# A change to a kernel

A Trainium2 kernel in raw Bass. Each change is traced through the code before it is run; then its result is given, and at the end why.

## The inputs

From the reference program:

~~~python
kernel_name = 'mk_adaln_ffn_d2_seqx_r8_ae1ce8'
~~~

The reference program's inputs, by name, type and shape:

~~~text
x: float32 [64, 32, 512]
cond_128: float32 [64, 128]
fside_S_0: float32 [32]
L0_cond_W0: float32 [128, 128]
L0_cond_b0: float32 [128]
L0_cond_W1: float32 [128, 128]
L0_cond_b1: float32 [128]
L0_cond_W2: float32 [128, 8]
L0_cond_b2: float32 [8]
L0_cond_weight: float32 [8, 32, 32, 1]
L0_cond_bias_k: float32 [8, 32]
L0_ffn_gate_q: int32 [1376, 512]
L0_ffn_gate_scale: float32 [1376]
L0_ffn_gate_A: float32 [512, 32]
L0_ffn_gate_B: float32 [32, 1376]
L0_ffn_up_q: int32 [1376, 512]
L0_ffn_up_scale: float32 [1376]
L0_ffn_up_A: float32 [512, 32]
L0_ffn_up_B: float32 [32, 1376]
L0_ffn_down_q: int32 [512, 1376]
L0_ffn_down_scale: float32 [512]
L0_ffn_down_A: float32 [1376, 32]
L0_ffn_down_B: float32 [32, 512]
L1_cond_weight: float32 [32, 8, 9]
L1_cond_c_weight: float32 [32, 128]
L1_ffn_weight: float32 [512, 512]
~~~

## The kernel

This version passes the check below. Parts that the changes do not touch are left out, as marked.

~~~python
from contextlib import ExitStack
from concourse import mybir
F32 = mybir.dt.float32
F32R = mybir.dt.float32r
BF16 = mybir.dt.bfloat16
I32 = mybir.dt.int32
ACT = mybir.ActivationFunctionType
ALU = mybir.AluOpType
AX_X = mybir.AxisListType.X
P = 128
B, S, H = 64, 32, 512
TOKENS = B * S
I = 1376
R = 32
EXPERTS = 8
TAPS, PAD = 9, 4
CONV_GROUPS = 4
Q_ZERO, Q_STEP, LR_SCALE = 7.5, 0.005, 0.02
FP8_MAX, AMAX_MIN = 448.0, 1e-12
HC = H // P
IC = -(-I // P)
GROUPS = TOKENS // P
GB = P // S
TILE = 512
TILES = TOKENS // TILE
TG = TILE // P
PHASES = H // P
SHIFTS = 3
Q = 2 * GB
CG = S // CONV_GROUPS
STEPS = (1,) + (2,) * (GROUPS // 2 - 1) + (1,)
RING = 8
OUTS = 4
WARM = (4, 2, 1, 6, 1, 2)
LRC = R * I // P
MIX_BANK, BIAS_BANK = 5, 4
FIRST_BANK = (6, 3, 7, MIX_BANK)
EARLY = 6
XT = 4
CONV_AFTER = (3, 3, 2, 8)
CONV_FROM = tuple(sum(CONV_AFTER[:j]) for j in range(TG))
XMAX, WMAX = PHASES * GROUPS, PHASES * GROUPS + 2
W_SPREAD = 5
W_EACH = 3
W_STEPS = 4
ROUND_SCALE, ROUND_MIN = 2.0 ** 20, 1.5 * 2.0 ** 14
COND_WIDTHS = (B, P, P, EXPERTS, 1, 1, EXPERTS)
COND_AT = tuple(sum(COND_WIDTHS[:n]) for n in range(len(COND_WIDTHS)))
COND_COLS = sum(COND_WIDTHS)
OB = P // S
def width(ic):
    return min(P, I - ic * P)
def build(nc, x, cond_pack, cond_w, bias_k, gate_q, up_q, gate_s, up_s,
          lr_a, lr_b, down_q, down_s, down_a, down_b, conv_w, ctx_w, fside, ffn_w,
          batch_mask, ident_in, sel_in, turned, bias_row, lr_b_rows, out):
    with ExitStack() as ctx:
        def sb(name, shape, dt, stack=ctx):
            return stack.enter_context(nc.sbuf_tensor(name, shape, dt))
        def sem(name):
            return ctx.enter_context(nc.semaphore(name))
        ps = ctx.enter_context(nc.psum_tensor("ps", [P, 8, 512], F32))
        x_nat = sb("x_nat", [P, GROUPS, H], F32)
        conv_wt = sb("conv_wt", [P, SHIFTS, 2, P], F32R)
        ctx_rhs = sb("ctx_rhs", [P, GB, S], F32R)
        ctx_pick = sb("ctx_pick", [P, GROUPS], F32R)
        stage = sb("stage", [P, 2, H], F32R)
        diag = sb("diag", [P, P], F32)
        ident = sb("ident", [P, P], F32)
        ones = sb("ones", [P, P], F32)
        y_buf = sb("y_buf", [P, 2, H], F32)
        small = sb("small", [P, 10], F32)
        amax = sb("amax", [P, WMAX + HC], F32)
        x1_hi = sb("x1_hi", [P, HC, TILE], F32R)
        x1_lo = sb("x1_lo", [P, HC, TILE], F32R)
        down_w = sb("down_w", [P, IC, H], F32R)
        lr_b4 = sb("lr_b4", [P, 2, I], F32R)
        down_b4 = sb("down_b4", [P, H], F32R)
        lr_a_w = sb("lr_a_w", [P, HC, 2, 2, R], F32R)
        down_a_w = sb("down_a_w", [P, IC, 2, R], F32R)
        down_sb = sb("down_sb", [P, H], F32)
        agg_b = sb("agg_b", [P, TOKENS], F32)
        mix = sb("mix", [P, GROUPS, P], F32)
        a_buf = sb("a_buf", [P, 2, TILE], F32)
        b_buf = sb("b_buf", [P, 2, TILE], F32)
        sel = sb("sel", [P, P], F32R)
        gate_sc = sb("gate_sc", [P, IC], F32)
        up_sc = sb("up_sc", [P, IC], F32)
        pd = sb("pd", [P, TILE], F32R)
        t4d = sb("t4d", [P, TILE], F32R)
        phase1 = ExitStack()
        gate_w = sb("gate_w", [P, HC * I], F32R, phase1)
# ... lines 92 to 112 left out
        stage_ctx_w = sb("stage_ctx_w", [P, S], F32, early)
        used = 4 * (COND_COLS + 2 * B + 3 * EXPERTS + B + 6 + S + S // OB * P + TILE + HC * 2 * R + P
                    + GB + GROUPS + S + S)
        pad_h = sb("pad_h", [P, (4 * IC * TILE - used) // 4 + 32], F32, early)
        stage_lr_b = sb("stage_lr_b", [P, 2, LRC], F32, early)
        lr_b_parts = sb("lr_b_parts", [P, 2, 2, LRC], F32R, early)
        warm_ones = sb("warm_ones", [P, TILE], BF16, early)
        pad_lr = sb("pad_lr", [P, 2 * I + H - 6 * LRC - TILE // 2], F32, early)
        stage_down_b = sb("stage_down_b", [P, H], F32, early)
        stage_down_a = sb("stage_down_a", [P, IC, R], F32, early)
        stage_conv = sb("stage_conv", [P, SHIFTS, P], F32, early)
        early.close()
        cond_sb, w0_sb, w1_sb, w2_sb, b0_sb, b1_sb, b2_sb = (
            cond_in_sb[0:rows, COND_AT[n]:COND_AT[n] + COND_WIDTHS[n]]
            for n, rows in enumerate((P, P, P, P, P, P, B)))
        phase2 = ExitStack()
        t_t = sb("t_t", [P, HC, TOKENS], F32, phase2)
        xt_own = [sb(f"xt{n}", [P, Q, P + 2], F32R, phase2) for n in range(2)]
        pad_2 = sb("pad_2", [P, 2 * HC * I - HC * TOKENS - 2 * Q * (P + 2)], F32, phase2)
        v16 = sb("v16", [P, 2, 2 * H], BF16, phase2)
        m16 = sb("m16", [P, 2, 2 * H], BF16, phase2)
        v_plus = sb("v_plus", [P, 2, 2 * H], F32, phase2)
        q_fp8 = sb("q_fp8", [P, 2, 2 * H], BF16, phase2)
        o_buf = sb("o_buf", [P, OUTS, 2 * H], F32, phase2)
        phase2.close()
        xt = [t[:] for t in xt_own] + [
            t[:].rearrange("p c t -> p (c t)")[:, 0:Q * (P + 2)].rearrange("p (q n) -> p q n", q=Q)
            for t in (x1_hi, x1_lo)]
        w_max, w_inv, x_max, x_inv, w_scale, w_round, x_scale, x_round, out_scale, out_inv = (
            small[:, n:n + 1] for n in range(10))
        conv_part = b_buf
        ffn_f = mix[:].rearrange("p g q -> p (g q)")
        ffn_q = agg_b[:, 0:TOKENS // 2].bitcast(BF16)
        w_abs16 = agg_b[:, TOKENS // 2:TOKENS // 2 + H // 2].bitcast(BF16)
        w_m16 = agg_b[:, TOKENS // 2 + H // 2:TOKENS // 2 + H].bitcast(BF16)
        w_plus = agg_b[:, TOKENS // 2 + H:TOKENS // 2 + 2 * H]
        cond_in = sem("cond_in")
        mixw_in = sem("mixw_in")
        sel_w_in = sem("sel_w_in")
        x_in = [sem(f"x_in{t}") for t in range(TILES)]
        lr_in = sem("lr_in")
        lrb_in = sem("lrb_in")
        lrb_stored, lrb_laid = sem("lrb_stored"), sem("lrb_laid")
        scale_in = sem("scale_in")
        down_in = sem("down_in")
        conv_in = sem("conv_in")
        q_in = [sem(f"q_in{n}") for n in range(RING)]
        ffn_in = sem("ffn_in")
        out_done = [sem(f"out_done{n}") for n in range(OUTS)]
        const_set = sem("const_set")
        mix_zero = sem("mix_zero")
        h0_mm, h0_act = sem("h0_mm"), sem("h0_act")
        h1_mm, h1_act = sem("h1_mm"), sem("h1_act")
        logit_mm = sem("logit_mm")
        soft = sem("soft")
        exp_done = sem("exp_done")
        att_tr = sem("att_tr")
        att_ready = sem("att_ready")
        mix_mm = sem("mix_mm")
        mix_ready, mix_saved, mix_rest = sem("mix_ready"), sem("mix_saved"), sem("mix_rest")
        aggb_mm, aggb_ready = sem("aggb_mm"), sem("aggb_ready")
        row_mm, row_ready, row_stored, row_in = sem("row_mm"), sem("row_ready"), sem("row_stored"), sem("row_in")
        ctx_mm, ctx_sum, ctx_full = sem("ctx_mm"), sem("ctx_sum"), sem("ctx_full")
        ctx_hi, ctx_ready = sem("ctx_hi"), sem("ctx_ready")
        q_ready = sem("q_ready")
        scale_ready = sem("scale_ready")
        lra_hi, lra_ready = sem("lra_hi"), sem("lra_ready")
        lrb_hi, lrb_ready = sem("lrb_hi"), sem("lrb_ready")
        down_hi, down_ready = sem("down_hi"), sem("down_ready")
        conv_hi, conv_ready = sem("conv_hi"), sem("conv_ready")
        cond_mm = sem("cond_mm")
        xs_ready = sem("xs_ready")
        x1_hi_ready, x1_lo_ready = sem("x1_hi_ready"), sem("x1_lo_ready")
        p_mm, p_hi_ready, p_lo_ready = sem("p_mm"), sem("p_hi_ready"), sem("p_lo_ready")
        sel_mm, t4_hi_ready, t4_lo_ready = sem("sel_mm"), sem("t4_hi_ready"), sem("t4_lo_ready")
        q_mm, l_mm = sem("q_mm"), sem("l_mm")
        ag_ready, au_ready = sem("ag_ready"), sem("au_ready")
        g_ready, u_ready = sem("g_ready"), sem("u_ready")
        silu_ready, h_ready = sem("silu_ready"), sem("h_ready")
        h_hi_ready, h_lo_ready = sem("h_hi_ready"), sem("h_lo_ready")
        down_mm = sem("down_mm")
        pd_mm, pd_hi_ready, pd_lo_ready = sem("pd_mm"), sem("pd_hi_ready"), sem("pd_lo_ready")
        seld_mm = sem("seld_mm")
        t4d_hi_ready, t4d_lo_ready = sem("t4d_hi_ready"), sem("t4d_lo_ready")
        down_l_mm = sem("down_l_mm")
        yq_ready, y_ready, x2_ready = sem("yq_ready"), sem("y_ready"), sem("x2_ready")
        stage_hi_ready, stage_lo_ready = sem("stage_hi_ready"), sem("stage_lo_ready")
        stored = sem("stored")
        xt_in = [sem(f"xt_in{n}") for n in range(XT)]
        xt_zero = sem("xt_zero")
        conv_mm, part_out, z_ready = sem("conv_mm"), sem("part_out"), sem("z_ready")
        amax_ready = sem("amax_ready")
        wmax, w_diag, w_row_mm, w_steps = sem("wmax"), sem("w_diag"), sem("w_row_mm"), sem("w_steps")
        xmax, x_diag, x_row_mm, x_steps = sem("xmax"), sem("x_diag"), sem("x_row_mm"), sem("x_steps")
        x_scale_ready = sem("x_scale_ready")
        v_ready, m_ready = sem("v_ready"), sem("m_ready")
        w_abs = sem("w_abs")
        wq_step = sem("wq_step")
        wmax_part = sem("wmax_part")
        v_plus_ready = sem("v_plus_ready")
        q_fp8_ready = sem("q_fp8_ready")
        ffn_mm, o_act, o_dve = sem("ffn_mm"), sem("o_act"), sem("o_dve")
        slots = [("gate", ic) if m == 0 else ("up", ic) for ic in range(IC) for m in range(2)]
        slots += [("down", ic) for ic in range(IC)]
        def slot_width(n):
            kind, ic = slots[n]
            return H if kind == "down" else HC * width(ic)
        def slot(n):
            return x_nat[:, GROUPS - RING + n % RING, 0:slot_width(n)].bitcast(I32)
        def slot_dram(n):
            kind, ic = slots[n]
            a = {"gate": gate_q, "up": up_q, "down": down_q}[kind]
            return a[:, H * ic:H * ic + slot_width(n)]
        def slot_weights(n):
            kind, ic = slots[n]
            w = {"gate": gate_w[:], "up": up_w[:], "down": down_w[:].rearrange("p c n -> p (c n)")}[kind]
            return w[:, H * ic:H * ic + slot_width(n)]
        def bank(ic, n):
            return 4 * (ic % 2) + n
        split_buf = [a_buf[:, 1, :], b_buf[:, 1, :], a_buf[:, 0, :], b_buf[:, 0, :]]
        pa = [h_hi[:, IC - 2, :], h_lo[:, IC - 2, :]]
        high_rows, low_rows = (slice(0, 64), slice(64, P)), (slice(64, P), slice(0, 64))
        t4 = [h_hi[:, IC - 1, :], h_lo[:, IC - 1, :]]
        steps = [(sum(STEPS[:n]), k) for n, k in enumerate(STEPS)]
        def by_chunk(ap, k):
            return ap[:, 0:k * H].rearrange("p (c q) -> p c q", c=HC)
        def conv_out(g, part):
            banks = ps[:, 2 * (g % 2):2 * (g % 2) + 2, :].rearrange("p k (b m n) -> p (k b) m n", b=2, m=2)
            return banks[:, :, part, :]
        def fused(g):
            return g % 4 != 3
        def evicted_before(g, by_act):
            return sum(fused(e) == by_act for e in range(g))
        def wait_evicted(engine, g):
            if fused(g):
                engine.wait_ge(o_act, evicted_before(g + 1, True))
            else:
                engine.wait_ge(o_dve, evicted_before(g + 1, False))
        def wait_o_free(engine, n, g):
            if n >= OUTS and g == steps[n][0]:
                engine.wait_ge(out_done[n % OUTS], 16 * (n // OUTS))
        def o_rows(n, g):
            j = g - steps[n][0]
            return o_buf[:, n % OUTS, j * H:(j + 1) * H]
        def plain(ap):
            return ap.bitcast(F32)
        def x_tile(dram, t):
            return dram[t * TILE:(t + 1) * TILE, :].rearrange("(g p) h -> p g h", p=P)
        def mix_cells(src, q, b, g0, g1):
            cells = src[q * S:(q + 1) * S, :].rearrange("p (o g b) -> p b g o", g=GROUPS, b=GB)[:, b, g0:g1]
            blocks = mix[b * S:(b + 1) * S, g0:g1, b * S:(b + 1) * S].rearrange("p g (o q) -> p q g o", q=OB)[:, q]
            return blocks, cells
        mix_kept = plain(stage[:, 0, :])
# ... lines 266 to 268 left out
        def _(sp):
# ... lines 270 to 274 left out
            def load_slot(n):
                if n >= RING:
                    sp.wait_ge(q_ready, n - RING + 1)
                sp.dma_start(slot(n), slot_dram(n)).then_inc(q_in[n % RING], 16)
            sp.dma_start(stage_lr_b[:].rearrange("p m n -> p (m n)"), lr_b).then_inc(lrb_in, 16)
            load_slot(0)
            sp.dma_start(x_nat[:, 0:TG, :], x_tile(x, 0)).then_inc(x_in[0], 16)
            for n in range(1, 4):
                load_slot(n)
# ... lines 284 to 291 left out
            sp.wait_ge(lrb_stored, 16)
            for half in range(2):
                sp.dma_start(plain(lr_b4[half * 2 * R:(half + 1) * 2 * R]),
                             lr_b_rows.rearrange("m v r n -> (v r) m n")).then_inc(lrb_laid, 16)
            for n in range(6, RING):
# ... lines 297 to 305 left out
            for n in range(RING, 2 * IC):
                load_slot(n)
            sp.dma_start(x_nat[:, TG:2 * TG, :], x_tile(x, 1)).then_inc(x_in[1], 16)
            for n in range(2 * IC, 3 * IC):
                load_slot(n)
            sp.wait_ge(q_ready, 3 * IC)
            for t in range(2, TILES):
                sp.dma_start(x_nat[:, t * TG:(t + 1) * TG, :], x_tile(x, t)).then_inc(x_in[t], 16)
            def store(g):
                sp.wait_ge(stage_hi_ready, g + 1)
                sp.wait_ge(stage_lo_ready, g + 1)
                sp.dma_start(turned[g].rearrange("m p h -> p m h"), plain(stage[:])).then_inc(stored, 16)
            def load(g):
                sp.wait_ge(stored, 16 * (g + 1))
                if g < XT:
                    sp.wait_ge(q_mm, 2 * TILES * IC)
                    sp.wait_ge(xt_zero, XT)
                else:
                    sp.wait_ge(conv_mm, g - XT + 1)
                sp.dma_start(plain(xt[g % XT][:, :, 1:P + 1]),
                             turned[g].rearrange("m (b c) (k n) -> (c k) (m b) n", b=GB, n=P)
                             ).then_inc(xt_in[g % XT], 16)
            for g in range((TILES - 1) * TG):
                if g == (TILES - 1) * TG - 1:
                    sp.wait_ge(cond_mm, TILES * HC)
                    sp.dma_start(ffn_f, ffn_w).then_inc(ffn_in, 16)
                store(g)
            for g in range(XT):
                load(g)
            for j in range(TG):
                for g in range(CONV_FROM[j] + XT, min(CONV_FROM[j] + CONV_AFTER[j] + XT, GROUPS)):
                    if j == TG - 1 and g == GROUPS - 3:
                        store(GROUPS - 1)
                    load(g)
                if j < TG - 1:
                    store((TILES - 1) * TG + j)
            for n, (g, k) in enumerate(steps):
                for e in range(g, g + k):
                    wait_evicted(sp, e)
                sp.dma_start(out[g * P:(g + k) * P, :].rearrange("(k p) h -> p k h", p=P),
                             o_buf[:, n % OUTS, 0:k * H].rearrange("p (k h) -> p k h", k=k)
                             ).then_inc(out_done[n % OUTS], 16)
            for n in range(OUTS):
                sp.wait_ge(out_done[n], 16 * len(range(n, len(steps), OUTS)))
        @block.tensor
        def _(pe):
            mm = nc.tensor.matmul
            def keep_clock(n):
                for _ in range(n):
                    mm(ps[:, 7, :], warm_ones[:, 0:P], warm_ones[:], start=True, stop=True)
            pe.wait_ge(const_set, 2)
            keep_clock(WARM[0])
            pe.wait_ge(cond_in, 16)
            mm(ps[:, 0, 0:B], w0_sb, cond_sb, start=True, stop=True).then_inc(h0_mm, 1)
            keep_clock(WARM[1])
            pe.wait_ge(h0_act, 1)
            mm(ps[:, 1, 0:B], w1_sb, h0[:], start=True, stop=True).then_inc(h1_mm, 1)
            keep_clock(WARM[2])
            pe.wait_ge(h1_act, 1)
            mm(ps[0:B, 2, 0:EXPERTS], h1[:], w2_sb, start=True, stop=True).then_inc(logit_mm, 1)
            keep_clock(WARM[3])
            pe.wait_ge(soft, 4)
            pe.wait_ge(lr_in, 2 * 16)
            nc.tensor.transpose(ps[0:EXPERTS, 3, 0:B], att[:], ident[0:B, 0:B]).then_inc(att_tr, 1)
            pe.wait_ge(att_ready, 1)
            pe.wait_ge(mixw_in, 2 * 16)
            for o in range(S // OB):
                last = mm(ps[:, MIX_BANK, o * B:(o + 1) * B], cond_w_sb[:, o, :], att_t[:], start=True, stop=True)
            last.then_inc(mix_mm, 1)
            keep_clock(WARM[4])
            pe.wait_ge(att_ready, 2)
            mm(ps[:, BIAS_BANK, :], ones[0:EXPERTS, :], att_bias[:].rearrange("k b s -> k (b s)"),
               start=True, stop=True).then_inc(aggb_mm, 1)
            mm(ps[0:B, 2, 0:S], att_t[:], bias_k_sb[:], start=True, stop=True).then_inc(row_mm, 1)
            def condition(t):
                pe.wait_ge(x_in[t], 16)
                for c in range(HC):
                    to = FIRST_BANK[c] if t == 0 else c
                    if to == MIX_BANK:
                        pe.wait_ge(mix_saved, 1)
                    for g in range(t * TG, (t + 1) * TG):
                        last = mm(ps[:, to, (g % TG) * P:(g % TG + 1) * P], x_nat[:, g, c * P:(c + 1) * P],
                                  mix[:, g, :], start=True, stop=True)
                    last.then_inc(cond_mm, 1)
            def down_repeat(t):
                pe.wait_ge(pd_hi_ready, t + 1)
                pe.wait_ge(pd_lo_ready, t + 1)
                mm(ps[:, 7, :], sel[:], pd[:], start=True, stop=True).then_inc(seld_mm, 1)
            def down_low_rank(t, j):
                if j == 0:
                    pe.wait_ge(t4d_hi_ready, t + 1)
                    pe.wait_ge(t4d_lo_ready, t + 1)
                mm(ps[:, 6 + j % 2, :], t4d[:, j * P:(j + 1) * P], down_b4[:],
                   start=True, stop=True).then_inc(down_l_mm, 1)
            def down(t, j):
                if j == 0:
                    pe.wait_ge(u_ready, t * IC + IC - 1)
                    if t == 0:
                        pe.wait_ge(down_ready, 1)
                if j >= 2:
                    pe.wait_ge(y_ready, t * TG + j - 1)
                for ic in range(IC):
                    k = width(ic)
                    if j == 0:
                        pe.wait_ge(h_lo_ready, t * IC + ic + 1)
                        if t == 0:
                            pe.wait_ge(q_ready, 2 * IC + ic + 1)
                    if j == 1 and ic == 3:
                        down_repeat(t)
                    if j == 1 and ic == 8:
                        down_low_rank(t, 0)
                    for part in (h_hi, h_lo):
                        first, end = ic == 0 and part is h_hi, ic == IC - 1 and part is h_lo
                        if j == 0:
                            low = mm(ps[0:2 * R, 6, :], down_a_w[0:k, ic].rearrange("p m r -> p (m r)"),
                                     part[0:k, ic, :], start=first, stop=end)
                        last = mm(ps[:, 4 + j % 2, :], part[0:k, ic, j * P:(j + 1) * P], down_w[0:k, ic, :],
                                  start=first, stop=end)
                if j == 0:
                    low.then_inc(pd_mm, 1)
                last.then_inc(down_mm, 1)
                if j > 0:
                    down_low_rank(t, j)
            def quantised_chunk(t, ic, m, c):
                if t == 0 and c == 0:
                    pe.wait_ge(q_ready, 2 * ic + m + 1)
                w = (gate_w, up_w)[m]
                k = width(ic)
                for part in (x1_hi, x1_lo):
                    last = mm(ps[0:k, bank(ic, 2 * m), :], w[:, H * ic + c * k:H * ic + (c + 1) * k],
                              part[:, c, :], start=c == 0 and part is x1_hi, stop=c == HC - 1 and part is x1_lo)
                if c == HC - 1:
                    last.then_inc(q_mm, 1)
            def quantised(t, ic, m):
                for c in range(HC):
                    quantised_chunk(t, ic, m, c)
            def low_rank(t, ic, m):
                mm(ps[0:width(ic), bank(ic, 2 * m + 1), :], lr_b4[:, m, ic * P:ic * P + width(ic)], t4[m],
                   start=True, stop=True).then_inc(l_mm, 1)
            def spread(diagonal, to, mm_sem):
                pe.wait_ge(diagonal, 1)
                mm(ps[:, to, 0:P], ones[:], diag[:], start=True, stop=True).then_inc(mm_sem, 1)
            def convolve(g):
                pe.wait_ge(xt_in[g % XT], 16 * (g // XT + 1))
                if g == 0:
                    pe.wait_ge(conv_ready, 1)
                    pe.wait_ge(ctx_ready, 2)
                    pe.wait_ge(u_ready, TILES * IC)
                if g >= 2:
                    pe.wait_ge(z_ready, g - 1)
                for b in range(GB):
                    bank_out = ps[:, 2 * (g % 2) + b // 2, :].rearrange("p (b n) -> p b n", b=2)
                    for k in range(SHIFTS):
                        for m in range(2):
                            mm(bank_out[:, b % 2, :], xt[g % XT][:, m * GB + b, k:k + P],
                               conv_wt[:, k].rearrange("p m n -> p (m n)"),
                               start=b % 2 == 0 and k == 0 and m == 0, stop=False)
                    if b % 2 == 1:
                        last = mm(bank_out[:, :, 0:P].rearrange("p b (f o) -> p b f o", f=PHASES),
                                  ctx_pick[:, g:g + 1].to_broadcast([P, P]),
                                  ctx_rhs[:, b - 1:b + 1].unsqueeze(2).to_broadcast([P, 2, PHASES, S]),
                                  start=False, stop=True)
                last.then_inc(conv_mm, 1)
            keep_clock(WARM[5])
            pe.wait_ge(mix_ready, 2)
            condition(0)
            def context():
                pe.wait_ge(conv_in, 4 * 16)
                for m in range(2):
                    last = mm(ps[m * B:(m + 1) * B, 3, 0:S], cond_sb, stage_ctx_w[:], start=True, stop=True)
                last.then_inc(ctx_mm, 1)
            for t in range(TILES):
                if t == 0:
# ... lines 479 to 481 left out
                for c in range(HC):
                    pe.wait_ge(x1_hi_ready, t * HC + c + 1)
                    pe.wait_ge(x1_lo_ready, t * HC + c + 1)
                    for part in (x1_hi, x1_lo):
                        last = mm(ps[:, bank(0, 1), :], lr_a_w[:, c].rearrange("p m v r -> p (m v r)"),
                                  part[:, c, :], start=c == 0 and part is x1_hi,
                                  stop=c == HC - 1 and part is x1_lo)
                    if c == HC - 1:
                        last.then_inc(p_mm, 1)
                    if t == 0:
                        quantised_chunk(0, 0, 0, c)
                        quantised_chunk(0, 0, 1, c)
                        quantised_chunk(0, 1, 0, c)
                if t == 0:
                    quantised(0, 1, 1)
                    context()
                else:
                    quantised(t, 0, 0)
                    quantised(t, 0, 1)
# ... lines 501 to 504 left out
                for m in range(2):
                    mm(ps[:, bank(1, 2 * m + 1), :], sel[:], pa[m], start=True, stop=True).then_inc(sel_mm, 1)
                if t == 0:
                    pe.wait_ge(ag_ready, 1)
# ... lines 509 to 541 left out
            def add_input(g):
                if g >= 8:
                    wait_evicted(pe, g - 8)
                mm(ps[:, g % 8, :], diag[:], x_nat[:, g, :], start=True, stop=False)
            pe.wait_ge(x_scale_ready, 6)
            pe.wait_ge(x2_ready, GROUPS)
            if fused(0):
                add_input(0)
            for n, (g0, k) in enumerate(steps):
                pe.wait_ge(q_fp8_ready, n + 1)
                for g in range(g0, g0 + k):
                    if not fused(g) and g >= 8:
                        wait_evicted(pe, g - 8)
                    for c in range(HC):
                        last = mm(ps[:, g % 8, :], by_chunk(q_fp8[:, n % 2], k)[:, c, (g - g0) * P:(g - g0 + 1) * P],
                                  ffn_q[:, c * H:(c + 1) * H], start=c == 0 and not fused(g), stop=c == HC - 1)
                    last.then_inc(ffn_mm, 1)
                for g in range(g0 + k, min(g0 + k + 2, GROUPS)):
                    if n + 1 < len(steps) and g < steps[n + 1][0] + steps[n + 1][1] and fused(g):
                        add_input(g)
        @block.scalar
        def _(act):
            copy, activation = ACT.Copy, nc.scalar.activation
            def load_table(n, func):
                activation(stat[:, 3 + n:4 + n], ones[0:B, 0:1], func)
# ... lines 567 to 583 left out
            for q in range(2, OB):
                for b in range(GB):
                    last = activation(*mix_cells(ps[:, MIX_BANK, :], q, b, 0, TG), copy)
            last.then_inc(mix_ready, 1)
            def split_high(t, c):
                act.wait_ge(xs_ready, t * HC + c + 1)
                activation(x1_hi[:, c, :], split_buf[c], copy).then_inc(x1_hi_ready, 1)
            def split_mixed(t):
                for c in range(HC):
                    split_high(t, c)
            def x_a_high(t):
                act.wait_ge(p_mm, t + 1)
                for m, rows in enumerate(high_rows):
                    activation(pa[m][rows], ps[rows, bank(0, 1), :], copy, scale=LR_SCALE).then_inc(p_hi_ready, 1)
            act.wait_ge(aggb_mm, 1)
            activation(agg_b[:, 0:TILE], ps[:, BIAS_BANK, :], copy).then_inc(aggb_ready, 1)
            act.wait_ge(mix_ready, 2)
            activation(mix_kept, ps[:, MIX_BANK, :], copy).then_inc(mix_saved, 1)
            split_mixed(0)
            act.wait_ge(sel_w_in, 16)
            activation(sel[:], stage_sel[:], copy)
            x_a_high(0)
            def spread_rest(q):
                act.wait_ge(mix_saved, 1)
                for b in range(GB):
                    activation(*mix_cells(mix_kept, q, b, TG, GROUPS), copy).then_inc(mix_rest, 1)
            def down_weights_high():
                act.wait_ge(down_in, 3 * 16)
                activation(down_a_w[:, :, 0, :], stage_down_a[:], copy).then_inc(down_hi, 1)
                activation(down_b4[:], stage_down_b[:], copy).then_inc(down_hi, 1)
            def repeated_high(t):
                for m in range(2):
                    act.wait_ge(sel_mm, 2 * t + m + 1)
                    activation(t4[m], ps[:, bank(1, 2 * m + 1), :], copy).then_inc(t4_hi_ready, 1)
            def convolution_high():
                act.wait_ge(conv_in, 4 * 16)
                activation(conv_wt[:, :, 0, :], stage_conv[:], copy).then_inc(conv_hi, 1)
                activation(ctx_pick[:], stage_mask[:, GB:], copy).then_inc(ctx_ready, 1)
                act.wait_ge(ctx_full, 1)
                activation(ctx_rhs[:].rearrange("p b o -> p (b o)"), y_buf[:, 1, 0:P], copy).then_inc(ctx_hi, 1)
            def down_parts_high(t):
                act.wait_ge(pd_mm, t + 1)
                activation(pd[0:2 * R, :], ps[0:2 * R, 6, :], copy, scale=LR_SCALE).then_inc(pd_hi_ready, 1)
            def down_high(t):
                act.wait_ge(seld_mm, t + 1)
                activation(t4d[:], ps[:, 7, :], copy).then_inc(t4d_hi_ready, 1)
            def h_high(t, ic):
                n = t * IC + ic
                act.wait_ge(h_ready, n + 1)
                k = width(ic)
                activation(h_hi[0:k, ic, :], a_buf[0:k, ic % 2, :], copy).then_inc(h_hi_ready, 1)
            def stage_high(g):
                act.wait_ge(x2_ready, g + 1)
                if g > 0:
                    act.wait_ge(stored, 16 * g)
                activation(stage[:, 0, :], x_nat[:, g, :], copy).then_inc(stage_hi_ready, 1)
            def conv_low(g):
                act.wait_ge(conv_mm, g + 1)
                if g == 0:
                    act.wait_ge(h_ready, TILES * IC)
                if g >= 2:
                    act.wait_ge(z_ready, g - 1)
                activation(conv_part[:, g % 2, :].rearrange("p (b n) -> p b n", b=GB), conv_out(g, 1),
                           copy).then_inc(part_out, 1)
            for t in range(TILES):
                if t > 0:
                    x_a_high(t)
                else:
                    act.wait_ge(scale_ready, 2)
                for ic in range(IC):
# ... lines 654 to 677 left out
                    if t == TILES - 1 and W_SPREAD <= ic < W_SPREAD + HC:
                        c = ic - W_SPREAD
                        if c == 0:
                            act.wait_ge(w_steps, 5)
                        else:
                            act.wait_ge(wq_step, (c - 1) * W_STEPS + 1)
                        activation(w_abs16, ffn_f[:, c * H:(c + 1) * H], ACT.Abs,
# ... lines 685 to 704 left out
            def magnitude(n, g, k):
                if n >= 2:
                    act.wait_ge(m_ready, n - 1)
                activation(by_chunk(v16[:, n % 2], k), t_t[:, :, g * P:(g + k) * P], ACT.Abs,
                           scale=x_round).then_inc(v_ready, 1)
            def evict(n, g0, k):
                for g in range(g0, g0 + k):
                    wait_o_free(act, n, g)
                    if fused(g):
                        act.wait_ge(ffn_mm, g + 1)
                        activation(o_rows(n, g), ps[:, g % 8, :], copy, scale=out_scale).then_inc(o_act, 1)
# ... lines 716 to 721 left out
                magnitude(n, *step)
            for n in range(len(steps) - 4, len(steps)):
                evict(n, *steps[n])
        @block.gpsimd
        def _(pool):
            nc.gpsimd.memset(mix[:], 0.0).then_inc(mix_zero, 1)
            pool.wait_ge(row_ready, 1)
            nc.gpsimd.dma_start(bias_row, row_sb).then_inc(row_stored, 16)
            pool.wait_ge(row_stored, 16)
            nc.gpsimd.dma_start(agg_b[:, TILE:], bias_row.rearrange("b o -> (b o)")[TILE:].partition_broadcast(P)
                                ).then_inc(row_in, 16)
            def stage_low(g):
                pool.wait_ge(stage_hi_ready, g + 1)
                nc.gpsimd.tensor_tensor(stage[:, 1, :], x_nat[:, g, :], plain(stage[:, 0, :]),
                                        ALU.subtract).then_inc(stage_lo_ready, 1)
            for t in range(TILES):
                for ic in range(IC):
                    n = t * IC + ic
                    k = width(ic)
                    pool.wait_ge(h_hi_ready, n + 1)
                    nc.gpsimd.tensor_tensor(h_lo[0:k, ic, :], a_buf[0:k, ic % 2, :], plain(h_hi[0:k, ic, :]),
                                            ALU.subtract).then_inc(h_lo_ready, 1)
                    if ic == 3 and t > 0:
                        stage_low(t * TG - 1)
                for j in range(TG if t + 1 < TILES else TG - 1):
                    n = t * TG + j
                    pool.wait_ge(y_ready, n + 1)
                    nc.gpsimd.tensor_tensor(x_nat[:, n, :], y_buf[:, j % 2, :], x_nat[:, n, :],
                                            ALU.add).then_inc(x2_ready, 1)
                    if j < TG - 1:
                        stage_low(n)
        @block.vector
        def _(dve):
            v = nc.vector
            v.memset(ones[:], 1.0).then_inc(const_set, 1)
            v.memset(warm_ones[:], 1.0).then_inc(const_set, 1)
            dve.wait_ge(cond_in, 16)
            dve.wait_ge(logit_mm, 1)
            v.tensor_tensor(logits[:], ps[0:B, 2, 0:EXPERTS], b2_sb, ALU.add).then_inc(soft, 1)
            dve.wait_ge(soft, 1)
            v.tensor_reduce(stat[:, 0:1], logits[:], AX_X, ALU.max, negate=True).then_inc(soft, 1)
            dve.wait_ge(exp_done, 1)
            v.reciprocal(stat[:, 2:3], stat[:, 1:2]).then_inc(soft, 1)
            dve.wait_ge(soft, 3)
            v.tensor_scalar(att[:], probs[:], stat[:, 2:3], None, ALU.mult).then_inc(soft, 1)
            dve.wait_ge(att_tr, 1)
            v.tensor_copy(att_t[:], ps[0:EXPERTS, 3, 0:B]).then_inc(att_ready, 1)
            dve.wait_ge(att_ready, 1)
            dve.wait_ge(mixw_in, 2 * 16)
            first = TILE // S
            v.tensor_tensor(att_bias[:], att_t[:, 0:first].unsqueeze(2).to_broadcast([EXPERTS, first, S]),
                            bias_k_sb[:].unsqueeze(1).to_broadcast([EXPERTS, first, S]),
                            ALU.mult).then_inc(att_ready, 1)
            dve.wait_ge(lra_hi, 1)
            v.tensor_tensor(lr_a_w[:, :, :, 1, :], stage_lr_a[:], plain(lr_a_w[:, :, :, 0, :]),
                            ALU.subtract).then_inc(lra_ready, 1)
            dve.wait_ge(lrb_hi, 1)
            v.tensor_tensor(lr_b_parts[:, :, 1, :], stage_lr_b[:], plain(lr_b_parts[:, :, 0, :]),
                            ALU.subtract).then_inc(lrb_ready, 1)
            dve.wait_ge(mix_mm, 1)
            dve.wait_ge(mix_zero, 1)
            for q in range(2):
                for b in range(GB):
                    last = v.tensor_copy(*mix_cells(ps[:, MIX_BANK, :], q, b, 0, TG))
            last.then_inc(mix_ready, 1)
            def convert(n):
                dve.wait_ge(q_in[n % RING], 16 * (n // RING + 1))
                v.tensor_scalar(slot_weights(n), slot(n), Q_ZERO, None, ALU.subtract).then_inc(q_ready, 1)
            def split_mixed(t):
                for c in range(HC):
                    dve.wait_ge(cond_mm, t * HC + c + 1)
                    v.tensor_tensor(split_buf[c], ps[:, FIRST_BANK[c] if t == 0 else c, :], agg_b[:, t * TILE:(t + 1) * TILE],
                                    ALU.add).then_inc(xs_ready, 1)
                    if c == 0 and t == 0:
                        convert(2)
                    if c > 0:
                        split_low(t, c - 1)
                split_low(t, HC - 1)
            def split_low(t, c):
                dve.wait_ge(x1_hi_ready, t * HC + c + 1)
                v.tensor_tensor(x1_lo[:, c, :], split_buf[c], plain(x1_hi[:, c, :]),
                                ALU.subtract).then_inc(x1_lo_ready, 1)
            def x_a_low(t):
                for m in range(2):
                    dve.wait_ge(p_hi_ready, 2 * t + m + 1)
                    v.scalar_tensor_tensor(pa[m][low_rows[m]], ps[high_rows[m], bank(0, 1), :], LR_SCALE,
                                           plain(pa[m][high_rows[m]]), ALU.mult, ALU.subtract).then_inc(p_lo_ready, 1)
            dve.wait_ge(row_mm, 1)
            v.tensor_copy(row_sb, ps[0:B, 2, 0:S]).then_inc(row_ready, 1)
            convert(0)
            convert(1)
            dve.wait_ge(aggb_ready, 1)
            split_mixed(0)
            for n in range(3, EARLY):
                convert(n)
            dve.wait_ge(scale_in, 2 * 16)
            v.tensor_scalar(gate_sc[:], gate_sc[:], Q_STEP, None, ALU.mult).then_inc(scale_ready, 1)
            v.tensor_scalar(up_sc[:], up_sc[:], Q_STEP, None, ALU.mult).then_inc(scale_ready, 1)
            x_a_low(0)
            dve.wait_ge(conv_in, 4 * 16)
            dve.wait_ge(ctx_mm, 1)
            v.tensor_tensor(y_buf[:, 0, 0:S], ps[:, 3, 0:S], stage_side[:], ALU.add).then_inc(ctx_sum, 1)
            dve.wait_ge(ctx_sum, 1)
            v.tensor_tensor(y_buf[:, 1, 0:P].rearrange("p (b o) -> p b o", b=GB),
                            y_buf[:, 0, 0:S].unsqueeze(1).to_broadcast([P, GB, S]),
                            stage_mask[:, 0:GB].unsqueeze(2).to_broadcast([P, GB, S]), ALU.mult).then_inc(ctx_full, 1)
            def down_a_low():
                dve.wait_ge(down_hi, 1)
                v.tensor_tensor(down_a_w[:, :, 1, :], stage_down_a[:], plain(down_a_w[:, :, 0, :]), ALU.subtract)
                dve.wait_ge(down_in, 3 * 16)
                v.tensor_scalar(down_sb[:], down_sb[:], Q_STEP, None, ALU.mult)
            def down_b_low():
                dve.wait_ge(down_hi, 2)
                for q in (1, 3):
                    rows = slice(q * S, (q + 1) * S)
                    last = v.tensor_tensor(down_b4[rows, :], stage_down_b[rows, :], plain(down_b4[rows, :]),
                                           ALU.subtract)
                last.then_inc(down_ready, 1)
            def convolution_low():
                dve.wait_ge(conv_hi, 1)
                v.tensor_tensor(conv_wt[:, :, 1, :], stage_conv[:], plain(conv_wt[:, :, 0, :]),
                                ALU.subtract).then_inc(conv_ready, 1)
                dve.wait_ge(ctx_hi, 1)
                low = ctx_rhs[B:P].rearrange("p b o -> p (b o)")
                v.tensor_tensor(low, y_buf[B:P, 1, 0:P], plain(low), ALU.subtract).then_inc(ctx_ready, 1)
            def down_scaled(t, j):
                n = t * TG + j
                dve.wait_ge(down_mm, n + 1)
                if n >= 2:
                    dve.wait_ge(x2_ready, n - 1)
                v.tensor_tensor(y_buf[:, j % 2, :], ps[:, 4 + j % 2, :], down_sb[:], ALU.mult).then_inc(yq_ready, 1)
            def down_parts_low(t):
                dve.wait_ge(pd_hi_ready, t + 1)
                v.scalar_tensor_tensor(pd[2 * R:P, :], ps[0:2 * R, 6, :], LR_SCALE, plain(pd[0:2 * R, :]), ALU.mult,
                                       ALU.subtract).then_inc(pd_lo_ready, 1)
            def down_low(t):
                dve.wait_ge(t4d_hi_ready, t + 1)
                v.tensor_tensor(t4d[64:P, :], ps[64:P, 7, :], plain(t4d[64:P, :]), ALU.subtract).then_inc(
                    t4d_lo_ready, 1)
            def down_sum(t, j):
                n = t * TG + j
                dve.wait_ge(down_l_mm, n + 1)
                dve.wait_ge(yq_ready, n + 1)
                v.tensor_tensor(y_buf[:, j % 2, :], ps[:, 6 + j % 2, :], y_buf[:, j % 2, :],
                                ALU.add).then_inc(y_ready, 1)
            def diagonal(col, largest, done):
                dve.wait_ge(largest, 1)
                v.tensor_scalar(diag[:], ident[:], amax[:, col:col + 1], None, ALU.mult).then_inc(done, 1)
            def scale_from(row_mm, at, largest, inverse, steps_done):
                dve.wait_ge(row_mm, 1)
                v.tensor_reduce(largest, ps[:, at, 0:P], AX_X, ALU.max).then_inc(steps_done, 1)
                dve.wait_ge(steps_done, 1)
                v.tensor_scalar(largest, largest, AMAX_MIN, None, ALU.max).then_inc(steps_done, 1)
                dve.wait_ge(steps_done, 2)
                v.reciprocal(inverse, largest).then_inc(steps_done, 1)
                dve.wait_ge(steps_done, 3)
            def weight_max(c):
                dve.wait_ge(ffn_in, 16)
                v.tensor_reduce(amax[:, WMAX + c:WMAX + c + 1], ffn_f[:, c * H:(c + 1) * H], AX_X, ALU.max,
                                apply_absolute_value=True).then_inc(wmax_part, 1)
            def weight_largest():
                dve.wait_ge(wmax_part, HC)
                v.tensor_reduce(amax[:, XMAX + 1:XMAX + 2], amax[:, WMAX:WMAX + HC], AX_X, ALU.max).then_inc(wmax, 1)
                diagonal(XMAX + 1, wmax, w_diag)
            def weight_scale():
                scale_from(w_row_mm, bank(W_SPREAD, 1), w_max, w_inv, w_steps)
                v.tensor_scalar(w_scale, w_inv, FP8_MAX, None, ALU.mult).then_inc(w_steps, 1)
                v.tensor_scalar(w_round, w_inv, FP8_MAX, ROUND_SCALE, ALU.mult,
                                ALU.mult).then_inc(w_steps, 1)
                dve.wait_ge(w_steps, 5)
            def round_weight(n):
# ... lines 893 to 901 left out
                elif n % W_STEPS == 2:
                    v.tensor_tensor(w_m16, w_plus, w_m16, ALU.subtract).then_inc(wq_step, 1)
                else:
                    v.tensor_scalar(ffn_q[:, c * H:(c + 1) * H], w_m16, FP8_MAX, -FP8_MAX, ALU.min,
                                    ALU.max).then_inc(wq_step, 1)
            def conv_sum(g):
                dve.wait_ge(part_out, g + 1)
                if g == 0:
                    dve.wait_ge(q_mm, 2 * TILES * IC)
                v.tensor_tensor(t_t[:, :, g * P:(g + 1) * P].rearrange("p f (b o) -> p b f o", b=GB),
                                conv_out(g, 0).rearrange("p b (f o) -> p b f o", f=PHASES),
                                conv_part[:, g % 2, :].rearrange("p (b f o) -> p b f o", b=GB, f=PHASES),
                                ALU.add).then_inc(z_ready, 1)
                dve.wait_ge(z_ready, g + 1)
                v.tensor_reduce(amax[:, PHASES * g:PHASES * (g + 1)], t_t[:, :, g * P:(g + 1) * P], AX_X, ALU.max,
                                apply_absolute_value=True).then_inc(amax_ready, 1)
            for t in range(TILES):
                if t > 0:
# ... lines 920 to 961 left out
                if t == TILES - 1:
                    dve.wait_ge(q_mm, 2 * TILES * IC)
                    for n in range(XT):
                        for at in (0, P + 1):
                            last = v.memset(plain(xt[n][:, :, at:at + 1]), 0.0)
                        last.then_inc(xt_zero, 1)
                down_parts_low(t)
                for j in range(TG):
# ... lines 970 to 984 left out
            dve.wait_ge(y_ready, n + 1)
            v.tensor_tensor(x_nat[:, n, :], y_buf[:, n % 2, :], x_nat[:, n, :], ALU.add).then_inc(x2_ready, 1)
            dve.wait_ge(stage_hi_ready, n + 1)
            v.tensor_tensor(stage[:, 1, :], x_nat[:, n, :], plain(stage[:, 0, :]),
                            ALU.subtract).then_inc(stage_lo_ready, 1)
            for g in range(CONV_FROM[-1], GROUPS):
# ... lines 991 to 1006 left out
            def round_from(n, g, k):
                dve.wait_ge(v_ready, n + 1)
                if n >= 2:
                    dve.wait_ge(q_fp8_ready, n - 1)
                v.tensor_scalar(m16[:, n % 2, 0:k * H], v16[:, n % 2, 0:k * H], ROUND_MIN, None,
                                ALU.max).then_inc(m_ready, 1)
            def add_round(n, g, k):
                dve.wait_ge(m_ready, n + 1)
                v.scalar_tensor_tensor(by_chunk(v_plus[:, n % 2], k), t_t[:, :, g * P:(g + k) * P], x_scale,
                                       by_chunk(m16[:, n % 2], k), ALU.mult, ALU.add).then_inc(v_plus_ready, 1)
            def subtract(n, g, k):
                dve.wait_ge(v_plus_ready, n + 1)
                if n >= 2:
                    dve.wait_ge(ffn_mm, steps[n - 1][0])
                v.tensor_tensor(q_fp8[:, n % 2, 0:k * H], v_plus[:, n % 2, 0:k * H], m16[:, n % 2, 0:k * H],
                                ALU.subtract).then_inc(q_fp8_ready, 1)
            def output(n, g0, k):
                for g in range(g0, g0 + k):
                    wait_o_free(dve, n, g)
                    if not fused(g):
                        dve.wait_ge(ffn_mm, g + 1)
                        v.scalar_tensor_tensor(o_rows(n, g), ps[:, g % 8, :], out_scale, x_nat[:, g, :],
                                               ALU.mult, ALU.add).then_inc(o_dve, 1)
            round_from(0, *steps[0])
# ... lines 1031 to 1039 left out
def kernel(x, cond_128, fside_S_0, L0_cond_W0, L0_cond_b0, L0_cond_W1, L0_cond_b1, L0_cond_W2, L0_cond_b2,
# ... lines 1041 to 1048 left out
    def chunked(w):
        w = a(w).T[order].reshape(HC, P, I)
        return np.concatenate([w[:, :, ic * P:ic * P + width(ic)].transpose(1, 0, 2).reshape(P, -1)
                               for ic in range(IC)], axis=1)
    def by_chunk(w):
        w = a(w)
        w = np.concatenate([w, np.zeros((IC * P - I,) + w.shape[1:], w.dtype)])
        return w.reshape(IC, P, -1).transpose(1, 0, 2).reshape(P, -1)
    def broadcast(w, n):
        return np.broadcast_to(a(w)[None, :], (n, len(w)))
    lr_a = np.stack([a(L0_ffn_gate_A)[order], a(L0_ffn_up_A)[order]], axis=1).reshape(HC, P, 2 * R).transpose(1, 0, 2)
    cond_pack = np.zeros((P, COND_COLS), np.float32)
    for at, w in zip(COND_AT, (a(cond_128).T, a(L0_cond_W0), a(L0_cond_W1), a(L0_cond_W2), a(L0_cond_b0)[:, None],
                               a(L0_cond_b1)[:, None], broadcast(L0_cond_b2, B))):
        cond_pack[:w.shape[0], at:at + w.shape[1]] = w
    w = a(L1_cond_weight)
    conv_w = np.zeros((S, PHASES, SHIFTS, PHASES, S), w.dtype)
    for c in range(S):
        same = slice(c // CG * CG, (c // CG + 1) * CG)
        for into in range(PHASES):
            for shift in range(SHIFTS):
# ... lines 1070 to 1077 left out
    arrays = {
# ... lines 1079 to 1085 left out
        "down_a": by_chunk(L0_ffn_down_A), "down_b": np.tile(a(L0_ffn_down_B)[:, order], (4, 1)),
# ... lines 1087 to 1093 left out
    aps = [nc.dram_tensor(k, v.shape, mybir.dt.from_np(v.dtype), kind="ExternalInput").ap()
           for k, v in arrays.items()]
    out = nc.dram_tensor("out", (TOKENS, H), F32, kind="ExternalOutput").ap()
    turned = nc.dram_tensor("turned", (GROUPS, 2, P, H), F32, kind="Internal").ap()
    bias_row = nc.dram_tensor("bias_row", (B, S), F32, kind="Internal").ap()
    lr_b_rows = nc.dram_tensor("lr_b_rows", (2, 2, R, I), F32, kind="Internal").ap()
# ... lines 1100 to 1105 left out
~~~

## The check

Each version is built for the chip and then run in the instruction-level simulator with its race detector on. The run must end, and the outputs must be finite and agree with the reference within bounds. A version can fail by a data race, a semaphore race, a deadlock, NaN or inf, wrong values, a read of memory that it has not written, or a refusal by the build. The simulator fills memory that was never written with NaN and refuses most reads of bytes that still belong to an earlier tile.

## Change 1, to the kernel above

~~~diff
--- before.py
+++ after.py
@@ -18,6 +18,7 @@
 Q_ZERO, Q_STEP, LR_SCALE = 7.5, 0.005, 0.02
 FP8_MAX, AMAX_MIN = 448.0, 1e-12
 HC = H // P
+HALF = P // 2
 IC = -(-I // P)
 GROUPS = TOKENS // P
 GB = P // S
@@ -180,7 +181,7 @@
         lrb_hi, lrb_ready = sem("lrb_hi"), sem("lrb_ready")
         down_hi, down_ready = sem("down_hi"), sem("down_ready")
         conv_hi, conv_ready = sem("conv_hi"), sem("conv_ready")
-        cond_mm = sem("cond_mm")
+        half_mm, cond_mm = [sem(f"half_mm{n}") for n in range(2)], sem("cond_mm")
         xs_ready = sem("xs_ready")
         x1_hi_ready, x1_lo_ready = sem("x1_hi_ready"), sem("x1_lo_ready")
         p_mm, p_hi_ready, p_lo_ready = sem("p_mm"), sem("p_hi_ready"), sem("p_lo_ready")
@@ -379,14 +380,21 @@
             mm(ps[0:B, 2, 0:S], att_t[:], bias_k_sb[:], start=True, stop=True).then_inc(row_mm, 1)
             def condition(t):
                 pe.wait_ge(x_in[t], 16)
-                for c in range(HC):
-                    to = FIRST_BANK[c] if t == 0 else c
-                    if to == MIX_BANK:
+                for phase in range(4):
+                    if t == 0 and phase == 1:
                         pe.wait_ge(mix_saved, 1)
+                    if phase >= 2:
+                        pe.wait_ge(half_mm[phase % 2], 2 * (t + 1))
                     for g in range(t * TG, (t + 1) * TG):
-                        last = mm(ps[:, to, (g % TG) * P:(g % TG + 1) * P], x_nat[:, g, c * P:(c + 1) * P],
-                                  mix[:, g, :], start=True, stop=True)
-                    last.then_inc(cond_mm, 1)
+                        for half in range(2):
+                            c = 2 * (phase % 2) + (half + phase // 2) % 2
+                            to = FIRST_BANK[c] if t == 0 else c
+                            rows = slice(half * HALF, (half + 1) * HALF)
+                            at = (g % TG) * P + half * HALF
+                            last = mm(ps[:, to, at:at + HALF], x_nat[rows, g, c * P:(c + 1) * P],
+                                      mix[rows, g, rows], start=True, stop=True)
+                            if g == (t + 1) * TG - 1:
+                                last.then_inc(half_mm[phase] if phase < 2 else cond_mm, 1)
             def down_repeat(t):
                 pe.wait_ge(pd_hi_ready, t + 1)
                 pe.wait_ge(pd_lo_ready, t + 1)
~~~

### Trace

1. The diff, hunk by hunk.
 - `HALF = P // 2` adds the constant 64.
 - `half_mm` is a list of two new semaphores beside `cond_mm`.
 - `condition(t)` is rewritten. Four phases replace the loop over `c`. Each matmul contracts 64 partitions (`rows`) of `x_nat` and `mix` and writes 64 columns (`at:at+HALF`) of bank `to`. Banks are `FIRST_BANK` = (6, 3, 7, 5) at t=0, and 0..3 later. The `mix_saved` wait moves to phase 1 of t=0. Phases 2 and 3 wait on `half_mm`. Increments go to `half_mm[phase]` in phases 0 and 1, and to `cond_mm` in phases 2 and 3.

2. Is the arithmetic preserved? `mix_cells` writes `mix[b*S:(b+1)*S, g, b*S:(b+1)*S]` with S=32, and the pool's memset of `mix` zeroes the rest. Each group is block diagonal with four blocks of 32, so rows 0..63 feed only columns 0..63 and rows 64..127 only columns 64..127. Dropping the off-diagonal halves drops zeros. Closed.

3. Are the operands legal? The stationary operand is `x_nat[rows, g, 128 columns]`, and the moving operand is `mix[rows, g, rows]`. Both start at partition 0 or 64, with K=64, N=64 and M=128. The output starts at PSUM partition 0. The Trainium skill's tensor engine page names 0/32/64/96 as row tile positions, and both operands agree on theirs. The output of 64 fp32 stays in one bank. Closed.

4. Which chunk does each half take? `c = 2 * (phase % 2) + (half + phase // 2) % 2`.
 - phase 0: half 0 gives c=0, half 1 gives c=1.
 - phase 1: half 0 gives c=2, half 1 gives c=3.
 - phase 2: half 0 gives (0+1)%2, so c=1; half 1 gives (1+1)%2, so c=0.
 - phase 3: half 0 gives c=3, half 1 gives c=2.
 Every chunk gets both halves, so coverage is complete: 4 groups times 128 columns for each c.

5. Can two row tiles meet in one bank? The Trainium skill's PSUM page says that different row tiles may not access the same bank at the same time, and that software must synchronise them. Within phase 0 at t=0, row tile 0 writes bank 6 and row tile 64 writes bank 3. In phase 2 row tile 0 writes bank 3 and row tile 64 writes bank 6. Between them stands `pe.wait_ge(half_mm[phase % 2], 2 * (t + 1))`. At t=0, phase 0 adds 1 from each half at g=3, so the value is 2 and phase 2 waits for 2. At t=1 the value is 4 and the wait is 4; at the last tile, t=3, it is 8 against 8. Phase 3 has the same count on `half_mm[1]`. The increments sit on the last matmuls of each half, and matmuls complete in program order. Closed by that wait.

6. Do the flags spoil data? Each matmul has `start=True, stop=True`. Clearing `has_written` leaves data intact, and nothing in these outputs accumulates. Closed.

7. Does the moved `mix_saved` wait deadlock? Bank 5 is c=3, first touched in phase 1 half 1, which follows the wait. The scalar engine sets `mix_saved` after `aggb_mm` and `mix_ready` reaching 2. Both come without `cond_mm`. PE issued the `aggb_mm` matmul before `condition(0)`. No cycle shows.

8. Totals for `cond_mm`: phases 2 and 3 each add 2, so 4 per tile, equal to HC. The SP wait `cond_mm, TILES * HC` is still reached at 16. Two further semaphores raise the count slightly. SBUF does not grow.

9. Does the order of the `cond_mm` increments still match the reader? The vector engine runs `dve.wait_ge(cond_mm, t * HC + c + 1)` and then reads the whole of bank `FIRST_BANK[c] if t == 0 else c`. The old loop incremented in the order c = 0, 1, 2, 3. From step 4, at g = TG-1, the new order is:
 - value 1: phase 2, half 0, chunk c=1 (bank 3).
 - value 2: phase 2, half 1, chunk c=0 (bank 6).
 - value 3: phase 3, half 0, chunk c=3 (bank 5).
 - value 4: phase 3, half 1, chunk c=2 (bank 7).
 For c=0 at t=0 the vector engine waits for 1, which is met when bank 3 is finished. The matmul still to come is row tile 64, g=3, writing bank 6 columns 448..511. The vector read covers `ps[:, 6, :]`, all 512 columns.

10. Does another line order that read after the write? Before `split_mixed(0)`, the vector engine waits on `row_mm`, the conversions' `q_in` and `aggb_ready`. All of these are earlier than, or unrelated to, the phase 2 matmul. Completion in program order helps in the other direction only: the value 1 proves that everything up to half 0 of g=3 is done, not the instruction after it. Nothing printed orders the half 1 write before the read. It is a PE write and a vector read of the same bytes, in the same bank and quadrants.

11. Middle and last trips: chunk c=2 waits for 3, which is chunk 3's increment, while row tile 64's g=3 write to bank 7 is outstanding. At t=1, c=0 waits for 5, which is met by bank 1, and reads bank 0. At t=3, c=2 waits for 15 and reads bank 2 before value 16. Chunks c=1 and c=3 wait for 2 and 4 within the tile, so they are covered. The fault repeats in every tile.

12. Could this be classed as a semaphore race? All `cond_mm` increments come from PE, whose matmuls complete in order, so the one that meets each value is determined. It is the wrong one for the data, which is a memory race.

13. The lines that call `condition(t)` for t>0 are left out, so the guards of banks 0..3 there cannot be judged; the verdict does not need them.

14. Weighing: the row-tile hazard, the likeliest danger, is closed by `half_mm`. The swapped halves reverse the completion order inside each pair, so `cond_mm` = 1 releases the read of bank 6 one matmul early. That pair is unordered on every schedule, even where timing happens to give right values. The forecast is a data race, first met at t=0, c=0, between the vector read of bank 6 and the last phase 2 matmul.

Verdict before the run: it fails with a data race (chance of passing: 4 in 100).

### Result

The version failed with a data race.

~~~text
PsumBankConflict: PSUM bank conflict (core 0): DVE READ(ps) and the earlier PE WRITE(ps) both use PSUM bank 6, partitions 0-31, and nothing orders them: the earlier instruction is PE instruction #54 and engine DVE is only synchronized with PE instructions through #53.
Prior Instruction I-336 :  PE Matmult out=[dt.float32@ps_set+3520:[[4096, 128], [1, 64]]] in=[dt.float32@mix_set+131520:[[2048, 64], [1, 64]], dt.float32@x_nat_set+525824:[[8192, 64], [1, 128]]] start_tensor_calc=True stop_tensor_calc=True tile_size=(64, 128) tile_position=(64, 0)  update:S[cond_mm]++1
Current Instruction I-3410 : DVE TensorTensor wait:S[cond_mm]>=1 out=[dt.float32@a_buf_set+512:[[1024, 128], [1, 512]]] in=[dt.float32@ps_set+3072:[[4096, 128], [1, 512]], dt.float32@agg_b_set:[[2048, 128], [1, 512]]] op=AluOpType.add  update:S[xs_ready]++1
~~~

## Trying a fix

Step 9 found this: prior I-336, PE #54 at `tile_position=(64, 0)`, is half 1's last write (`ps_set+3520`, bank 6, column 448). Current I-3410 waits only for `cond_mm` 1, from #53. Phases 2 and 3 must finish chunks in reader order; swapping their halves keeps every count.

~~~diff
--- before.py
+++ after.py
@@ -387,5 +387,5 @@
                         pe.wait_ge(half_mm[phase % 2], 2 * (t + 1))
                     for g in range(t * TG, (t + 1) * TG):
-                        for half in range(2):
+                        for half in ((0, 1) if phase < 2 else (1, 0)):
                             c = 2 * (phase % 2) + (half + phase // 2) % 2
                             to = FIRST_BANK[c] if t == 0 else c
~~~

In phases 2 and 3 half 1 now comes first, so the `cond_mm` increments come from chunks 0, 1, 2, 3, each after that chunk's last matmul. The `half_mm` waits still separate the row tiles that reuse a bank, and `cond_mm` still gains 4 per tile. No semaphore or buffer is added. The remaining risk is a hidden fault from the left-out guards of banks 0..3 at later tiles, or a row-tile hazard with neighbouring matmuls. Chance of passing: 88 in 100.

The patched version passed the check.

The pass confirms that the swapped halves satisfy `cond_mm`, `half_mm` and the left-out readers in the simulator; the patched version was not run on a chip. The patch cures the fault and gives up only the alternation of halves from phase 1 to phase 2. In the cause, "must finish chunks in reader order" holds only while the reader keeps its counts: with the old order, waiting for the second increment of each pair before reading chunk 0 or 2 would also cover that chunk's last write. The forecast's risk in left-out guards was a guess.

## Why change 1 failed

The deciding rule, from the code, is that, where nothing else orders the read after the write, a wait must reach at least the count that the last needed write raises. Before the change the loop over `c` finished chunks 0, 1, 2, 3 in that order, so `t * HC + c + 1` always included the chunk being read.

The Trainium skill's PSUM page says a TensorE write and a VectorE read overlapping in one bank and quadrant raise `PSUM_COLLISION`, and the reader mostly gets wrong data. A chip is exposed whenever they overlap; not run.

The trace in hindsight. Steps 9 and 10 decided it, and the message confirms both. Step 11's claim that c=1 and c=3 were covered holds, since their waits are 2 and 4.

The patched version's pass settles, for the simulator, that the 64-row operands and the `half_mm` waits of steps 3 and 5 are accepted. The callers of `condition(t)` for t>0 are left out, as step 13 said; the message shows only t=0, so the fault in later tiles rests on the same arithmetic, not on a message.

To carry over. When a producer loop is reordered while its consumer still counts one shared semaphore, list which chunk each increment now finishes and compare it with the chunk each wait releases.
